# A change to a kernel

A Trainium2 kernel in raw Bass. Each change is traced through the code before it is run; then its result is given, and at the end why.

## The inputs

From the reference program:

~~~python
kernel_name = 'mk_gnn_preln_d1_gnn_r16_673c24'
~~~

The reference program's inputs, by name, type and shape:

~~~text
x: float32 [1024, 512]
src: int32 [16384]
dst: int32 [16384]
L0_gnn_cond: float32 [16, 256, 512]
L0_gnn_bn_w: float32 [512]
L0_gnn_bn_b: float32 [512]
L0_gnn_gcn_in_w: float32 [512, 512]
L0_gnn_gcn_in_b: float32 [512]
L0_gnn_gcn_out_w: float32 [512, 512]
L0_gnn_gcn_out_b: float32 [512]
L0_gnn_Wq: float32 [4, 512, 512]
L0_gnn_Wk: float32 [4, 512, 512]
L0_gnn_Wv: float32 [4, 512, 512]
L0_gnn_Wo: float32 [4, 512, 512]
L0_gnn_ln2_w: float32 [4, 512]
L0_gnn_ln2_b: float32 [4, 512]
L0_gnn_ln3_w: float32 [4, 512]
L0_gnn_ln3_b: float32 [4, 512]
L0_gnn_geglu_w: float32 [4, 512, 4096]
L0_gnn_geglu_b: float32 [4, 4096]
L0_gnn_ffo_w: float32 [4, 2048, 512]
L0_gnn_ffo_b: float32 [4, 512]
~~~

## The kernel

This version passes the check below. Parts that the changes do not touch are left out, as marked.

~~~python
import concourse.bass as bass
from concourse import mybir
from contextlib import ExitStack
def gnn_preln_kernel(
    nc: bass.Bass,
    x: bass.AP,
    src: bass.AP,
    dst: bass.AP,
    condT: bass.AP,
    pieces: bass.AP,
    cols: bass.AP,
    rows: bass.AP,
    out: bass.AP,
):
# ... lines 15 to 24 left out
    NT, KC = N // P, D // P
    GROUPS = condT.shape[0]
    M = condT.shape[3] // 2
    PAIRS = 4
# ... lines 29 to 32 left out
    UNITS = GROUPS * PAIRS
    MG = 8
    PIECES = 4 * MG
# ... lines 36 to 41 stand in the diff
    SET_PIECES = [DOWN_PIECE[q] + 1 + c for q in range(MG - 1) for c in range(2)]
    FIRST_ORDER = (0, 1, 2, 3, 8, 9, 4, 5, 6, 7)
    COL = {"bn_w": 0, "bn_b": 4, "ln2_w": 8, "ln2_b": 24, "ln3_w": 40, "ln3_b": 56, "geglu_b": 72}
# ... lines 45 to 50 left out
    G_FIRST, G_STEP = 15, 14
# ... lines 52 to 60 left out
    with ExitStack() as ctx:
        def sb(name, shape, dt, where=ctx):
            return where.enter_context(nc.sbuf_tensor(name, shape, dt))
        def sem(name):
            return ctx.enter_context(nc.semaphore(name))
        stage = sb("stage", [P, 2, 1024], f32)
        o_full = sb("o_full", [P, PAIRS, P], f32)
# ... lines 68 to 110 left out
        (oT_hi, oT_lo), (sums_s,) = overlay(
            [("oT_hi", [P, PAIRS, P], f32r), ("oT_lo", [P, PAIRS, P], f32r)],
            [("sums_s", [P, 4, 256], f32)])
        (h,), (oh_s, oh_d, iota0, iota1, shift, minus, before, ones16, ind, ge, per_col, need_row), (_, raw0) = overlay(
            [("h", [P, NT, D], f32)],
            [("oh_s", [P, RING, P], f16), ("oh_d", [P, RING, HALF], f16), ("iota0", [P, SLOTS + 1], f16),
             ("iota1", [P, HALF], f16), ("shift", [P, HALF], f16), ("minus", [P, P], f16),
             ("before", [P, P], f16), ("ones16", [P, P], f16), ("ind", [P, NT, P], f16),
             ("ge", [P, SLOTS], f16), ("per_col", [P, NT], f16), ("need_row", [P, P], f16)],
# ... lines 120 to 204 left out
        ps = ctx.enter_context(nc.psum_tensor("ps", [P, 8, 512], f32))
# ... lines 206 to 241 left out
        w_hi_ok, w_ok = sem("w_hi_ok"), sem("w_ok")
# ... lines 243 to 252 left out
        o_hi_ok, o_ok, wo_mm, h_att, z3_ok, h_bias = (sem("o_hi_ok"), sem("o_ok"), sem("wo_mm"),
                                                      sem("h_att"), sem("z3_ok"), sem("h_bias"))
        t3_mm, full3_ok, x3_hi_ok, x3_ok = sem("t3_mm"), sem("full3_ok"), sem("x3_hi_ok"), sem("x3_ok")
        u_mm, gel_ok, ff_ok, f_hi_ok, f_ok, ffo_mm, h_ffo = (
            sem("u_mm"), sem("gel_ok"), sem("ff_ok"), sem("f_hi_ok"), sem("f_ok"), sem("ffo_mm"),
            sem("h_ffo"))
# ... lines 259 to 265 stand in the diff
            eng.sem_inc(waited, 1)
        def bits(ap):
            return ap.bitcast(f32)
# ... lines 269 to 277 left out
        def set_piece(q, c):
            return DOWN_PIECE[q - 1] + 1 + c
        def set_place(part, c):
            return (wg_hi, wg_lo)[part][:, 1 - c].rearrange("p k v n -> p (k v n)")[:, 0:7 * 256]\
                .rearrange("p (b n) -> p b n", n=256)
# ... lines 283 to 292 stand in the diff
                    4: (xT3_hi, xT3_lo)[part][1][:, 0:2, :]}[n]
        def x_block(n, tiles):
            row, col = {11: (0, 0), 12: (0, 1), 21: (1, 0), 22: (1, 1)}[n]
            return z3[:, 4 * col + tiles.start:4 * col + tiles.stop, 256 * row:256 * row + 256]
# ... lines 297 to 299 left out
            return t_place(part, n)[:, :, tiles.start * P:tiles.stop * P].rearrange("p k (t n) -> p t k n", n=P)
        def t_whole(n, tiles):
            return t_sum(n, tiles).rearrange("p t (k n) -> p t k n", n=P)
# ... lines 303 to 309 stand in the diff
            sp.dma_start(ends_i[:, 1, :], dst).then_inc(ends_in, 16)
            for half in range(2):
                r = slice(half * NT // 2, (half + 1) * NT // 2)
# ... lines 313 to 315 left out
            def piece(n, slot, first=False):
                if not first:
                    sp.wait_ge(w_ok, n - 1)
                sp.dma_start(stage[:, slot, :], pieces[FIRST_ORDER[n]]).then_inc(stage_in[slot], 16)
# ... lines 320 to 331 left out
            for n in range(7, FIRST_PIECES):
                piece(n, n % 2)
            sp.wait_ge(w_ok, FIRST_PIECES)
            def load_raw(g):
                sp.dma_start(stage[:, :, :].rearrange("p a n -> p (a n)"),
# ... lines 337 to 341 left out
            with sp.Fori(0, L) as l:
# ... lines 343 to 346 left out
                def load_piece(r, at):
                    sp.wait_ge(w_ok, FIRST_PIECES + PIECES * l + r - 1)
                    sp.dma_start(stage[:, r % 2, :], pieces[FIRST_PIECES + PIECES * l + at])                      .then_inc(stage_in[r % 2], 16)
# ... lines 350 to 353 left out
                def load_set(q, c):
                    r = set_piece(q, c)
                    place = stage[:, r % 2, :].rearrange("p (b k n) -> p b k n", b=4, k=2)
                    sp.wait_ge(w_ok, FIRST_PIECES + PIECES * l + r - 1)
                    for v in range(2):
                        part = pieces[bass.ds(FIRST_PIECES + PIECES * l + 4 * q - 1, 2)]                            .rearrange("r p (k v n) -> p r k v n", k=2, v=2)[:, :, :, v, c * P:(c + 1) * P]
                        for row in range(2):
                            sp.dma_start(place[:, (1 + row, 3 * row)[v]], part[:, row]).then_inc(set_in[c], 16)
# ... lines 362 to 372 left out
                sp.wait_ge(w_ok, FIRST_PIECES + PIECES * l + DOWN_PIECE[MG - 1] + 1)
# ... lines 374 to 377 left out
                sp.wait_ge(w_ok, FIRST_PIECES + PIECES * l + PIECES)
# ... lines 379 to 381 left out
            sp.wait_ge(w_ok, FIRST_PIECES + PIECES * L)
# ... lines 383 to 393 left out
        def _(pool):
            pool.sem_inc(f_ok, 2)
            pool.sem_inc(x3_ok, 2)
# ... lines 397 to 415 left out
            def rsqrt(k):
                wait_apart(pool, ln, 2 * k + 2)
                pool.tensor_scalar(veps[:, :], mv[:, 1:2], EPS, None, ALU.add).then_inc(rs, 1)
                pool.wait_ge(rs, 2 * k + 1)
                pool.tensor_tensor(rstd[:, :], veps[:, :], mhalf[:, 0:1], ALU.pow).then_inc(rs, 1)
            def w_low(n, slot, hi, lo):
                pool.wait_ge(w_hi_ok, n + 1)
                pool.tensor_tensor(lo, stage[:, slot, :], bits(hi), ALU.subtract).then_inc(w_ok, 1)
            pool.wait_ge(d5_ok, 1)
            pool.wait_ge(iota_ok, 1)
            pool.tensor_tensor(d_low[:, :, :], d5[:, 0, :].unsqueeze(2).broadcast_to([P, CHUNKS, 32]),
                               iota0[:, 0:32].unsqueeze(1).broadcast_to([P, CHUNKS, 32]),
                               ALU.subtract).then_inc(d_low_ok, 1)
            for half in range(2):
                part = slice(half * NT // 2, (half + 1) * NT // 2)
                pool.wait_ge(x_ln, NT * half + NT)
                pool.tensor_scalar(x_veps[:, part], x_mv[:, part, 1], EPS, None, ALU.add).then_inc(x_rs, 1)
# ... lines 433 to 435 left out
                pool.tensor_tensor(x_nm[:, part], x_mv[:, part, 0], x_rstd[:, part], ALU.mult).then_inc(x_rs, 1)
                pool.wait_ge(x_rs, 4 * half + 3)
                pool.tensor_scalar(x_nm[:, part], x_nm[:, part], -1.0, None, ALU.mult).then_inc(x_rs, 1)
# ... lines 439 to 441 left out
            pool.tensor_scalar(x_veps[:, 0:KC], x_mv[:, 0:KC, 1], EPS, None, ALU.add).then_inc(b_rs, 1)
# ... lines 443 to 446 left out
            def zero_q():
                pool.memset(bits(qbd_hi[:, :, :, :]), 0.0).then_inc(qb_zero, 1)
                pool.memset(bits(qbd_lo[:, :, :, :]), 0.0).then_inc(qb_zero, 1)
# ... lines 450 to 457 left out
            with pool.Fori(0, L) as l:
                norm0 = 2 * NT * l
                def x2_low(g):
                    pool.wait_ge(x2_hi_ok, GROUPS * l + g + 1)
                    pool.tensor_tensor(xT2_lo[:, :, :].rearrange("p k n -> p (k n)"), full[:, 0, :],
                                       bits(xT2_hi[:, :, :].rearrange("p k n -> p (k n)")),
                                       ALU.subtract).then_inc(x2_ok, 1)
# ... lines 465 to 470 left out
                def x3_low(t):
                    r = slice(t % 4 * P, (t % 4 + 1) * P)
                    pool.wait_ge(x3_hi_ok, NT * l + t + 1)
                    for ks in (slice(0, 2), slice(2, KC)):
                        last = pool.tensor_tensor(xT3_lo[t // 4][:, ks, r],
                                                  z3[:, t, :].rearrange("p (k n) -> p k n", n=P)[:, ks, :],
                                                  bits(xT3_hi[t // 4][:, ks, r]), ALU.subtract)
                    last.then_inc(x3_ok, 1)
                def f_low(q, s, half, c):
                    pool.wait_ge(f_hi_ok, 32 * l + 4 * q + s + 1)
                    pool.tensor_tensor(f_lo[q % 2][:, c, half * HALF:(half + 1) * HALF], ff[:, s % 2, :],
                                       bits(f_hi[q % 2][:, c, half * HALF:(half + 1) * HALF]),
                                       ALU.subtract).then_inc(f_ok, 1)
                def down_low(q):
                    r = DOWN_PIECE[q]
                    w_low(FIRST_PIECES + PIECES * l + r, r % 2, down_place(0, q), down_place(1, q))
                def ahead_low(m):
                    r = AHEAD_PIECE[m]
                    w_low(FIRST_PIECES + PIECES * l + r, r % 2, attn_place(0, m // 2, m % 2), attn_place(1, m // 2, m % 2))
# ... lines 490 to 517 stand in the diff
                    f_low(q, 3, 0, 1)
                    if q + 1 < MG:
                        set_low(q + 1, 1)
# ... lines 521 to 523 left out
                wait_apart(pool, f_ok, 2 + 32 * l + 32)
# ... lines 525 to 530 left out
        def _(act):
            def w_high(n, slot, place):
                wait_apart(act, stage_in[slot], 8 * n + (16 if slot == 0 else 8))
                act.activation(place, stage[:, slot, :], ACT.Copy).then_inc(w_hi_ok, 1)
            def cond_high(n, slot, part, raw):
                act.activation(cond_hi[slot][:, 2 * part:2 * part + 2, :].rearrange("p k n -> p (k n)"), raw[:, part, :],
                               ACT.Copy).then_inc(c_hi, 1)
            act.wait_ge(col_mm, 1)
            act.activation(per_col[:, :], ps[:, 0, 0:NT], ACT.Copy).then_inc(col_ok, 1)
            act.activation(deg[:, :], ps[:, 0, 0:NT], ACT.Copy).then_inc(col_ok, 1)
# ... lines 541 to 546 left out
            act.activation(need[0:NT, :], ps[0:NT, 1, 0:1], ACT.Copy, scale=1.0 / P, bias=(P - 1) / 2 / P)\
                .then_inc(need_ok, 1)
            act.wait_ge(need_ok, 1)
            act.activation(need[0:NT, :], need[0:NT, :], ACT.Copy, bias=ROUND).then_inc(need_ok, 1)
# ... lines 551 to 560 left out
            def z1_of(t):
                act.wait_ge(x_rs, 4)
                act.activation(z1[:, t, :], x1[:, t, :], ACT.Identity, scale=x_rstd[:, t:t + 1],
                               bias=x_nm[:, t:t + 1]).then_inc(x0_ok, 1)
# ... lines 565 to 569 left out
            def y_high(k):
                act.wait_ge(bn_ok, 3)
                act.activation(yT_hi[:, k, :], x0T[:, k, :], ACT.Identity, scale=bn[:, k:k + 1],
                               bias=bn[:, KC + k:KC + k + 1]).then_inc(y_hi, 1)
            def y_by_scalar(k):
                act.activation(y_place(k), x0T[:, k, :], ACT.Identity, scale=bn[:, k:k + 1],
                               bias=bn[:, KC + k:KC + k + 1]).then_inc(y_far, 1)
            def xs_high(use, t):
                act.wait_ge(xs_ok, NT * use + t + 1)
                act.activation(xs_hi[:, t, :], xs_of(use, t), ACT.Copy).then_inc(xs_hi_ok, 1)
# ... lines 580 to 584 left out
            def sign(c):
                if c >= RING:
                    act.wait_ge(oh_used, c - RING + 1)
                act.activation(oh_d[:, c % RING, 0:SLOTS + 1], iota0[:, :], ACT.Sign, scale=-1.0,
                               bias=chunk[:, c:c + 1])\
# ... lines 590 to 610 left out
            for t in range(NT):
                first = G_FIRST + 1 + G_STEP * t
# ... lines 613 to 668 left out
            with act.Fori(0, L) as l:
                def raw_here(n):
                    wait_apart(act, raw_in, 16 * GROUPS * l + 16 * n + 16)
                def v_high(u, mc, slot, bank=V_BANK):
                    act.wait_ge(v_mm, u + 1)
                    act.activation(v_hi[:, slot, mc, :], ps[:, bank, :], ACT.Copy).then_inc(v_hi_ok, 1)
                def k_high(u):
                    act.wait_ge(k_mm, u + 1)
                    act.activation(kT_hi[:, :], ps[:, K_BANK, :], ACT.Copy).then_inc(k_hi_ok, 1)
# ... lines 678 to 681 left out
                def q_copy(g):
                    act.wait_ge(q_mm, g + 1)
                    act.activation(q_sb[:, :], ps[:, Y_BANK, :], ACT.Copy, scale=Q_SCALE).then_inc(q_ok, 1)
# ... lines 685 to 692 left out
                def o_high(g):
                    act.wait_ge(o_part_ok, 2 + PAIRS * g + PAIRS)
                    act.activation(oT_hi[:, :, :], o_full[:, :, :], ACT.Copy).then_inc(o_hi_ok, 1)
                def x3_high(t):
                    wait_apart(act, t3_mm, NT * l + t + 1)
                    for k in range(KC):
                        last = act.activation(z3[:, t, k * P:(k + 1) * P],
                                              ps[:, T3_BANK[t], k * P:(k + 1) * P], ACT.Identity,
                                              scale=cols_sb[:, bass.ds(COL["ln3_w"] + KC * l + k, 1)],
                                              bias=cols_sb[:, bass.ds(COL["ln3_b"] + KC * l + k, 1)])
# ... lines 703 to 707 left out
                def piece_high(r, place):
                    wait_apart(act, stage_in[r % 2], 16 * (FIRST_PIECES // 2 + LOADS * l + loads(r)))
                    act.activation(place, stage[:, r % 2, :], ACT.Copy).then_inc(w_hi_ok, 1)
                def up_high(r):
                    piece_high(r, up_place(0, 0, r))
                def unit(u, g, p, par, last=False, first=False, opens_last=False):
# ... lines 714 to 717 left out
                    for b in range(2):
                        e = act.activation(pe_[:, b, :], ps[:, S_BANK, b * M:(b + 1) * M], ACT.Exp,
                                           bias=nmx[:, b:b + 1], accum_out=rsum[:, b:b + 1])
# ... lines 721 to 731 left out
                    if p == 0 and not first:
# ... lines 733 to 740 left out
                    act.activation(pT[:, :, 0, :], ps[:, T_BANK, :].rearrange("p (c n) -> p c n", n=P),
                                   ACT.Copy)\
# ... lines 743 to 753 left out
                def body(g, par, last=False, ahead=True):
                    u, gg = UNITS * l + PAIRS * g, GROUPS * l + g
                    for p in range(1, 4):
                        unit(u + p, gg, p, par, last)
                        if ahead and p == 2:
                            raw_here(g + 2)
                            cond_high(g + 2, par, 0, stage)
                        if ahead and p == 3:
# ... lines 762 to 774 stand in the diff
                q_high(GROUPS * l)
                unit(UNITS * l, GROUPS * l, 0, 0, first=True)
# ... lines 777 to 780 left out
                body(GROUPS - 1, 1, last=True, ahead=False)
                o_high(GROUPS * l + GROUPS - 1)
# ... lines 783 to 789 stand in the diff
                    r = DOWN_PIECE[q]
                    piece_high(r, down_place(0, q))
                def ahead_high(m):
                    r = AHEAD_PIECE[m]
                    piece_high(r, attn_place(0, m // 2, m % 2))
# ... lines 795 to 809 stand in the diff
                        act.wait_ge(wo_mm, GROUPS * l + GROUPS)
                    act.wait_ge(t_ok, 8 * l + 4 * part + {1: 1, 3: 2, 2: 3}[n])
# ... lines 812 to 818 stand in the diff
                    if q == 1 and s == 0:
                        act.wait_ge(t_lo_ok, 7 * l + 7)
# ... lines 821 to 865 stand in the diff
                    if q + 1 < MG:
                        sums_high(q + 1, 0)
                    f_high(q, 2, 1, 1)
                    set_gelu(q, 1, 1)
                    f_high(q, 3, 0, 1)
# ... lines 871 to 879 stand in the diff
                for m in range(5, 8):
                    ahead_high(m)
            act.wait_ge(w_ok, FIRST_PIECES + PIECES * L)
            act.wait_ge(c_lo, 2 * GROUPS * L + 2)
            for t in range(NT):
                act.wait_ge(hT_mm, t + 1)
                act.activation(yT_hi[:, :, t * P:(t + 1) * P],
                               ps[:, t, :].rearrange("p (k n) -> p k n", n=P), ACT.Copy).then_inc(y_hi, 1)
            act.wait_ge(at_in, 16)
            for t in range(NT):
                act.activation(at_hi[:, t, :], at16b[:, t, :], ACT.Copy, bias=FLUSHES * MID_LOW)\
# ... lines 891 to 896 left out
            for t in range(NT):
                act.wait_ge(res_in[t // (NT // 2)], 16)
                act.activation(z_end(t), x_end(t), ACT.Identity, scale=x_rstd[:, t:t + 1], bias=x_nm[:, t:t + 1])\
                    .then_inc(x_end_ok, 1)
        @block.vector
        def _(dve):
# ... lines 903 to 931 left out
            dve.tensor_scalar(pay_half[:, :, 1], ends_i[:, 1, :], 1.0, -0.5, ALU.add, ALU.mult).then_inc(pay_ok, 1)
            dve.tensor_scalar(pay_half[:, :, 0], low_i[:, :], -0.5, None, ALU.mult).then_inc(pay_ok, 1)
            dve.tensor_scalar(lane_of, iota1[:, 0:P], P + 0.5, None, ALU.subtract).then_inc(pay_ok, 1)
# ... lines 935 to 956 left out
            dve.tensor_reduce(pos, pos_in.rearrange("p b c -> p c b"), AX.X, ALU.add).then_inc(pos_ok, 1)
            dve.wait_ge(pos_ok, 2)
            dve.tensor_scalar(chunk_up, pos, 1.0 / P, ROUND, ALU.mult, ALU.add).then_inc(pos_ok, 1)
            dve.wait_ge(pos_ok, 3)
            dve.tensor_scalar(chunk[:, :], chunk_up, ROUND, 0.5, ALU.subtract, ALU.add).then_inc(pos_ok, 1)
            dve.wait_ge(pos_ok, 4)
            dve.scalar_tensor_tensor(lane[:, :], chunk[:, :], -float(P), pos, ALU.mult, ALU.add).then_inc(pos_ok, 1)
# ... lines 964 to 997 left out
            def cond_low(n, slot, part, raw):
                wait_apart(dve, c_hi, 2 * n + part + 1)
                place = slice(2 * part, 2 * part + 2)
                dve.tensor_tensor(cond_lo[slot][:, place, :].rearrange("p k n -> p (k n)"), raw[:, part, :],
                                  bits(cond_hi[slot][:, place, :].rearrange("p k n -> p (k n)")), ALU.subtract)\
                    .then_inc(c_lo, 1)
# ... lines 1004 to 1226 left out
            with dve.Fori(0, L) as l:
# ... lines 1228 to 1315 left out
                def residual(g, k):
                    dve.wait_ge(wo_mm, GROUPS * l + g + 1)
                    dve.tensor_tensor(h[:, g, :], h[:, g, :], ps[:, Y_BANK, :], ALU.add).then_inc(h_att, 1)
                    wait_apart(dve, h_att, GROUPS * l + g + 2)
                    norm_stats(k, [h[:, g, :]])
                def z3_of(g, k):
                    norm_wait(k)
                    dve.tensor_scalar(z3[:, g, :], h[:, g, :], mv[:, 0:1], rstd[:, 0:1],
                                      ALU.subtract, ALU.mult).then_inc(z3_ok, 1)
                    if not (isinstance(g, int) and g >= NT - 2):
                        add_bias(g)
                def add_bias(g):
                    dve.wait_ge(z3_ok, GROUPS * l + g + 1)
                    dve.tensor_tensor(h[:, g, :], h[:, g, :], bias_row[:, :], ALU.add).then_inc(h_bias, 1)
                def up_low(r):
                    n = FIRST_PIECES + PIECES * l + r
                    wait_apart(dve, w_hi_ok, n + 1)
                    dve.tensor_tensor(up_place(1, 0, r), stage[:, r, :], bits(up_place(0, 0, r)), ALU.subtract)\
                        .then_inc(w_ok, 1)
                def x2_low(g):
                    dve.wait_ge(x2_hi_ok, g + 1)
                    dve.tensor_tensor(xT2_lo[:, :, :].rearrange("p k n -> p (k n)"), full[:, 0, :],
                                      bits(xT2_hi[:, :, :].rearrange("p k n -> p (k n)")),
                                      ALU.subtract).then_inc(x2_ok, 1)
                def x3_low(t):
                    r = slice(t % 4 * P, (t % 4 + 1) * P)
                    wait_apart(dve, x3_hi_ok, NT * l + t + 1)
                    wait_apart(dve, x3_ok, 2 + NT * l + t)
                    dve.tensor_tensor(xT3_lo[t // 4][:, :, r], z3[:, t, :].rearrange("p (k n) -> p k n", n=P),
                                      bits(xT3_hi[t // 4][:, :, r]), ALU.subtract).then_inc(x3_ok, 1)
                def body(g, par, last=False, ahead=True):
# ... lines 1347 to 1349 left out
                    if ahead:
                        cond_low(GROUPS * l + g + 2, par, 0, stage)
                    if not last:
                        unit(u + 4, gg + 1, 0, 1 - par, t=g + 1)
                        if ahead:
                            cond_low(GROUPS * l + g + 2, par, 1, stage)
                    else:
                        o_part(u + 3, 3)
                        x3_low(5)
                        o_low(gg)
                x2_full(GROUPS * l)
# ... lines 1361 to 1369 stand in the diff
                unit(UNITS * l, GROUPS * l, 0, 0, first=True)
                dve.wait_ge(row_in, 16 * l + 32)
                body(0, 0)
# ... lines 1373 to 1378 left out
                def value_bias(q, c):
                    return cols_sb[:, bass.ds(COL["geglu_b"] + 32 * l + 2 * q + c, 1)]
                def mlp_step(s):
                    n = 32 * l + s
                    dve.wait_ge(f_ok, n + 1)
                    dve.wait_ge(gel_ok, n + 1)
                    dve.scalar_tensor_tensor(ff[:, s % 2, :], ps[:, step_bank(0, 0, s, 0), :], value_bias(0, s % 2),
                                             gel[:, s % 2, :], ALU.add, ALU.mult).then_inc(ff_ok, 1)
                def t_sums(part, which):
                    for n in which:
                        a, b, after = {1: (12, 11, 0), 3: (22, 12, 0), 2: (22, 11, 1), 4: (21, 22, 3)}[n]
                        wait_apart(dve, x3_ok, 2 + NT * l + (NT - 1, NT)[part])
                        if after:
                            dve.wait_ge(t_ok, 8 * l + 4 * part + after)
                        dve.tensor_tensor(t_sum(n, T_TILES[part]), x_block(a, T_TILES[part]), x_block(b, T_TILES[part]),
                                          ALU.subtract).then_inc(t_ok, 1)
                def t_low(n, part):
                    wait_apart(dve, t_hi_ok, 7 * l + 3 * part + {1: 1, 3: 2, 2: 3}[n])
                    dve.tensor_tensor(t_split(1, n, T_TILES[part]), t_whole(n, T_TILES[part]),
                                      bits(t_split(0, n, T_TILES[part])), ALU.subtract).then_inc(t_lo_ok, 1)
                def t4_low():
                    wait_apart(dve, t_hi_ok, 7 * l + 7)
# ... lines 1401 to 1407 stand in the diff
                    wait_apart(dve, set_in[c], 64 * ((MG - 1) * l + q))
                    dve.wait_ge(w_ok, FIRST_PIECES + PIECES * l + before_it + 1)
                    dve.tensor_tensor(s1, a21, a22, ALU.add).then_inc(s_ok, 1)
                    dve.tensor_tensor(s3, a11, a21, ALU.subtract).then_inc(s_ok, 1)
                    dve.wait_ge(s_ok, 4 * n + 1)
                    dve.tensor_tensor(s2, s1, a11, ALU.subtract).then_inc(s_ok, 1)
# ... lines 1414 to 1420 stand in the diff
                    dve.tensor_tensor(pre, ps[:, y, :], pre, ALU.add).then_inc(sum_ok, 1)
                    dve.wait_ge(block_mm, 7 * n + 3)
                    dve.wait_ge(sum_ok, 5 * n + 1)
                    dve.tensor_tensor(pre_5, ps[:, z, :], pre, ALU.add).then_inc(sum_ok, 1)
                    dve.wait_ge(block_mm, 7 * n + 4)
# ... lines 1426 to 1445 stand in the diff
                        dve.wait_ge(ffo_mm, 64 * l + 8 * q + t + 1)
                        dve.tensor_tensor(h[:, t, :], h[:, t, :], ps[:, down_bank(q, t), :], ALU.add)\
                            .then_inc(h_ffo, 1)
                        if q == MG - 1 and t == 1:
                            wait_apart(dve, h_ffo, 64 * l + 64 - NT + 1)
                            norm_stats(norm0 + 2 * NT, [h[:, 0, :]])
                add_bias(NT - 2)
                x3_low(NT - 2)
                t_sums(0, (1,))
                residual(NT - 1, norm0 + 2 * NT - 1)
# ... lines 1456 to 1478 stand in the diff
                        set_last(q, 0)
                    set_first(q, 1)
# ... lines 1481 to 1493 stand in the diff
            for t in range(NT):
                dve.wait_ge(y_hi, KC + t + 1)
                y_end = slice(t * P, (t + 1) * P)
                dve.tensor_tensor(yT_lo[:, :, y_end], ps[:, t, :].rearrange("p (k n) -> p k n", n=P),
                                  bits(yT_hi[:, :, y_end]), ALU.subtract).then_inc(y_lo, 1)
            gcn_end()
        @block.tensor
        def _(pe):
            def product(bank, steps, first=True, last=True):
                n = len(steps)
                for i, (l_hi, l_lo, r_hi, r_lo) in enumerate(steps):
                    pe.matmul(bank, l_hi, r_hi, start=(first and i == 0), stop=False)
                    pe.matmul(bank, l_hi, r_lo, start=False, stop=False)
                    end = pe.matmul(bank, l_lo, r_hi, start=False, stop=(last and i == n - 1))
# ... lines 1508 to 1545 left out
            for c in range(CHUNKS):
# ... lines 1547 to 1567 left out
                if c in range(G_FIRST, G_FIRST + G_STEP * NT, G_STEP):
                    t = (c - G_FIRST) // G_STEP
                    if t == 0:
                        pe.wait_ge(y_lo, KC)
                        pe.wait_ge(w_ok, 2)
# ... lines 1573 to 1681 left out
            with pe.Fori(0, L) as l:
# ... lines 1683 to 1732 left out
                def q_product(g, first=False):
                    pe.wait_ge(x2_ok, g + 1)
                    if not first:
# ... lines 1736 to 1747 left out
                def t3(t):
                    pe.wait_ge(z3_ok, NT * l + t + 1)
# ... lines 1750 to 1759 left out
                                     xT3_hi[half][:, k, r], xT3_lo[half][:, k, r]) for k in range(KC)])
                def mlp_step(j, a, s):
# ... lines 1762 to 1768 stand in the diff
                        pe.matmul(ps[:, bank, :], hi[:, a, r], moving[0][:, n, :], start=(first and n == 0), stop=False,
                                  skip_group_check=True)
                        pe.matmul(ps[:, bank, :], hi[:, a, r], moving[1][:, n, :], start=False, stop=False,
# ... lines 1772 to 1805 stand in the diff
                    if not (first or last and p == 3):
                        k_product(u + 1, (p + 1) % 4, par if p < 3 else 1 - par)
# ... lines 1808 to 1813 left out
                    if p == 3 and last:
                        pe.wait_ge(w_ok, FIRST_PIECES + PIECES * l + 2)
                        pe.wait_ge(x3_ok, 2 + NT * l + 2)
                        mlp_product(0, 0, 0, 0, slice(0, 2 * P))
                    if not first:
# ... lines 1819 to 1842 left out
                    if p == 3 and last:
                        t3(5)
                        pe.wait_ge(x3_ok, 2 + NT * l + 4)
# ... lines 1846 to 1854 left out
                pe.wait_ge(w_ok, PIECES * l + FIRST_PIECES)
# ... lines 1856 to 1860 left out
                q_product(GROUPS * l, first=True)
# ... lines 1862 to 1867 left out
                unit(UNITS * l, GROUPS * l, 0, 0, first=True)
# ... lines 1869 to 1875 left out
                def down_product(q):
                    pe.wait_ge(w_ok, FIRST_PIECES + PIECES * l + DOWN_PIECE[q] + 1)
                    pe.wait_ge(f_ok, 2 + 32 * l + 4 * q + 4)
# ... lines 1879 to 1886 stand in the diff
                                                            for c in range(2)]).then_inc(ffo_mm, 1)
                pe.wait_ge(o_part_ok, 2 + UNITS * l + UNITS - 1)
                t3(6)
                mlp_product(0, 0, 0, 1, slice(2 * P, HALF)).then_inc(u_mm, 1)
# ... lines 1891 to 1893 left out
                mlp_product(0, 0, 1, 1).then_inc(u_mm, 1)
                t3(7)
                pe.wait_ge(x3_ok, 2 + NT * l + 6)
                mlp_product(0, 0, 2, 0, slice(0, 2 * P))
                pe.wait_ge(ff_ok, 32 * l + 1)
                mlp_product(0, 0, 2, 1, slice(0, 2 * P))
                pe.wait_ge(x3_ok, 2 + NT * l + NT)
# ... lines 1901 to 1911 stand in the diff
                    last = pe.transpose(ps[:, t, k * P:(k + 1) * P], h[:, t, k * P:(k + 1) * P], ident[:, :])
                last.then_inc(hT_mm, 1)
            pe.wait_ge(w_ok, FIRST_PIECES + PIECES * L)
# ... lines 1915 to 1955 left out
~~~

## The check

Each version is built for the chip and then run in the instruction-level simulator with its race detector on. The run must end, and the outputs must be finite and agree with the reference within bounds. A version can fail by a data race, a semaphore race, a deadlock, NaN or inf, wrong values, a read of memory that it has not written, or a refusal by the build. The simulator fills memory that was never written with NaN and refuses most reads of bytes that still belong to an earlier tile.

## Change 1, to the kernel above

~~~diff
--- before.py
+++ after.py
@@ -36,6 +36,7 @@
     FIRST_PIECES = 10
     SETS = 2 * (MG - 1)
     A11, A12, A22, S1, S2, S3, S4 = range(7)
+    A21 = S1
     DOWN_PIECE = [2, 6, 10, 14, 18, 22, 25, 28]
     AHEAD_PIECE = [5, 9, 13, 17, 21, 29, 30, 31]
     LOADS = (PIECES - SETS) // 2
@@ -259,7 +260,7 @@
         block_mm, p1_ok, sum_ok, s_ok, a_hi_ok = (sem("block_mm"), sem("p1_ok"), sem("sum_ok"), sem("s_ok"),
                                                   sem("a_hi_ok"))
         set_in = [sem("set_in0"), sem("set_in1")]
-        t_ok, t_hi_ok, t_lo_ok = sem("t_ok"), sem("t_hi_ok"), sem("t_lo_ok")
+        t_ok, t_hi_ok, t_lo_ok, x12_mm = sem("t_ok"), sem("t_hi_ok"), sem("t_lo_ok"), sem("x12_mm")
         block = ctx.enter_context(nc.Block())
         def wait_apart(eng, on, value):
             eng.wait_ge(on, value)
@@ -283,10 +284,13 @@
         def loads(r):
             others = [n for n in range(r + 1) if n % 2 == r % 2 and n not in SET_PIECES]
             return len(others)
+        def short_set(l, q, c):
+            return (SETS - 1) * l + 2 * (q - 1) + c - 1
         def set_banks(q, c):
             return range(0, 4) if (q + c) % 2 == 0 else range(4, 8)
         def down_bank(q, t):
-            return 4 + t % 4 if q % 2 == 0 or q == MG - 1 else t % 4
+            c = t // 4 if q < MG - 1 else 1 - t // 4
+            return set_banks(min(q + 1, MG - 1), c)[t % 4]
         def t_place(part, n):
             w = (w_hi, w_lo)[part]
             return {1: w[:, 3, 0:2, :], 2: w[:, 3, 2:4, :], 3: w[:, 2, 2:4, :],
@@ -303,7 +307,6 @@
         T_TILES = (slice(0, 3), slice(3, 4))
         pre = full[:, 0, :]
         pre_5 = full[:, 1, :]
-        value = o_full[:, :, :].rearrange("p a n -> p (a n)")
         @block.sync
         def _(sp):
             sp.dma_start(ends_i[:, 0, :], src).then_inc(ends_in, 16)
@@ -490,28 +493,39 @@
                 def set_low(q, c):
                     r = set_piece(q, c)
                     hi, lo = set_place(0, c), set_place(1, c)
+                    full_set = (q, c) == (1, 0)
+                    if not full_set:
+                        pool.wait_ge(s_ok, 4 * (short_set(l, q, c) + 1))
                     pool.wait_ge(a_hi_ok, SETS * l + 2 * (q - 1) + c + 1)
                     pool.tensor_tensor(lo[:, 0:3, :], stage[:, r % 2, 256:1024].rearrange("p (b n) -> p b n", n=256),
                                        bits(hi[:, 0:3, :]), ALU.subtract)
                     pool.wait_ge(w_hi_ok, FIRST_PIECES + PIECES * l + r + 1)
-                    pool.tensor_tensor(lo[:, 3:7, :], sums_s[:, :, :], bits(hi[:, 3:7, :]), ALU.subtract).then_inc(w_ok, 1)
+                    if full_set:
+                        pool.tensor_tensor(lo[:, A21, :], stage[:, r % 2, 0:256], bits(hi[:, A21, :]),
+                                           ALU.subtract).then_inc(w_ok, 1)
+                    else:
+                        pool.tensor_tensor(lo[:, 3:7, :], sums_s[:, :, :], bits(hi[:, 3:7, :]),
+                                           ALU.subtract).then_inc(w_ok, 1)
                 x3_low(0)
                 x3_low(1)
                 rsqrt(norm0 + 2 * NT - 2)
                 rsqrt(norm0 + 2 * NT - 1)
-                pool.wait_ge(z3_ok, NT * l + NT)
+                wait_apart(pool, x3_ok, 2 + NT * l + NT)
                 down_low(0)
+                set_low(1, 0)
                 f_low(0, 0, 0, 0)
                 f_low(0, 1, 0, 1)
-                set_low(1, 0)
                 f_low(0, 2, 1, 0)
                 f_low(0, 3, 1, 1)
                 set_low(1, 1)
                 ahead_low(0)
                 for q in range(1, MG):
-                    down_low(q)
+                    if q > 1:
+                        down_low(q)
                     f_low(q, 0, 1, 0)
                     f_low(q, 1, 0, 0)
+                    if q == 1:
+                        down_low(q)
                     if q + 1 < MG:
                         set_low(q + 1, 0)
                     f_low(q, 2, 1, 1)
@@ -762,13 +776,13 @@
                             cond_high(g + 2, par, 1, stage)
                     if not last:
                         unit(u + 4, gg + 1, 0, 1 - par, opens_last=isinstance(g, int) and g == GROUPS - 2)
-                raw_here(1)
-                for part in range(2):
-                    cond_high(1, 1, part, stage)
                 v_high(UNITS * l, 0, 0, V_BANK)
                 x2_high(GROUPS * l)
                 v_high(UNITS * l + 1, 1, 0, V_BANK + 1)
                 k_high(UNITS * l)
+                raw_here(1)
+                for part in range(2):
+                    cond_high(1, 1, part, stage)
                 q_copy(GROUPS * l)
                 v_high(UNITS * l + 2, 2, 0, V_BANK + 2)
                 act.wait_ge(qb_zero, 2 * l + 2)
@@ -783,7 +797,7 @@
                 def gate_bias(q, c):
                     return cols_sb[:, bass.ds(COL["geglu_b"] + 32 * l + 16 + 2 * q + c, 1)]
                 def gelu(s):
-                    wait_apart(act, u_mm, 4 * l + s + 1)
+                    wait_apart(act, u_mm, 6 * l + s + 1)
                     act.activation(gel[:, s % 2, :], ps[:, step_bank(0, 0, s, 1), :], ACT.Gelu,
                                    bias=gate_bias(0, s % 2)).then_inc(gel_ok, 1)
                 def down_high(q):
@@ -795,15 +809,20 @@
                 def blocks_high(q, c):
                     r = set_piece(q, c)
                     wait_apart(act, set_in[c], 64 * ((MG - 1) * l + q))
-                    if q > 1:
-                        act.wait_ge(block_mm, 7 * (SETS * l + 2 * (q - 2) + c + 1))
+                    if (q, c) == (2, 0):
+                        act.wait_ge(u_mm, 6 * l + 6)
+                    elif q > 1:
+                        act.wait_ge(block_mm, 7 * (short_set(l, q - 1, c) + 1))
                     elif c:
-                        act.wait_ge(u_mm, 4 * l + 4)
+                        act.wait_ge(u_mm, 6 * l + 4)
                     act.activation(set_place(0, c)[:, 0:3, :],
                                    stage[:, r % 2, 256:1024].rearrange("p (b n) -> p b n", n=256), ACT.Copy)\
                         .then_inc(a_hi_ok, 1)
+                def a21_high():
+                    act.activation(set_place(0, 0)[:, A21, :], stage[:, set_piece(1, 0) % 2, 0:256], ACT.Copy)\
+                        .then_inc(w_hi_ok, 1)
                 def sums_high(q, c):
-                    act.wait_ge(s_ok, 4 * (SETS * l + 2 * (q - 1) + c + 1))
+                    act.wait_ge(s_ok, 4 * (short_set(l, q, c) + 1))
                     act.activation(set_place(0, c)[:, 3:7, :], sums_s[:, :, :], ACT.Copy).then_inc(w_hi_ok, 1)
                 def t_high(n, part):
                     if (n, part) == (1, 0):
@@ -812,7 +831,7 @@
                     act.activation(t_split(0, n, T_TILES[part]), t_whole(n, T_TILES[part]), ACT.Copy).then_inc(t_hi_ok, 1)
                 def t4_high():
                     act.wait_ge(t_ok, 8 * l + 8)
-                    act.wait_ge(u_mm, 4 * l + 4)
+                    act.wait_ge(x12_mm, l + 1)
                     act.activation(t_split(0, 4, slice(0, 4)), t_whole(4, slice(0, 4)), ACT.Copy).then_inc(t_hi_ok, 1)
                 def f_high(q, s, half, c):
                     act.wait_ge(ff_ok, 32 * l + 4 * q + s + 1)
@@ -821,45 +840,55 @@
                     act.activation(f_hi[q % 2][:, c, half * HALF:(half + 1) * HALF], ff[:, s % 2, :], ACT.Copy)\
                         .then_inc(f_hi_ok, 1)
                 def p1_copy(q, c):
-                    n = SETS * l + 2 * (q - 1) + c
+                    n = short_set(l, q, c)
                     wait_apart(act, block_mm, 7 * n + 1)
                     act.activation(pre, ps[:, set_banks(q, c)[0], :], ACT.Copy).then_inc(p1_ok, 1)
                 def set_gelu(q, c, e):
-                    n = SETS * l + 2 * (q - 1) + c
+                    n = short_set(l, q, c)
                     wait_apart(act, sum_ok, 5 * n + (3, 5)[e])
                     act.activation(gel[:, e, :], gel[:, e, :], ACT.Gelu, bias=gate_bias(q, c)).then_inc(gel_ok, 1)
+                def full_gelu(e):
+                    x, y, z, v = set_banks(1, 0)
+                    wait_apart(act, u_mm, 6 * l + 5 + e)
+                    act.activation(gel[:, e, :], ps[:, (v, y)[e], :], ACT.Gelu, bias=gate_bias(1, 0)).then_inc(gel_ok, 1)
                 x3_high(6)
                 gelu(0)
                 down_high(0)
                 t_high(1, 0)
+                blocks_high(1, 0)
+                a21_high()
                 t_high(3, 0)
                 x3_high(7)
                 f_high(0, 0, 0, 0)
+                gelu(1)
                 t_high(2, 0)
-                gelu(1)
-                blocks_high(1, 0)
                 f_high(0, 1, 0, 1)
                 for n in (1, 3, 2):
                     t_high(n, 1)
-                sums_high(1, 0)
                 gelu(2)
                 f_high(0, 2, 1, 0)
                 gelu(3)
+                blocks_high(1, 1)
+                sums_high(1, 1)
+                f_high(0, 3, 1, 1)
                 t4_high()
-                f_high(0, 3, 1, 1)
-                blocks_high(1, 1)
-                p1_copy(1, 0)
-                sums_high(1, 1)
                 ahead_high(0)
                 for q in range(1, MG):
                     if q > 1:
                         p1_copy(q, 0)
-                    down_high(q)
-                    set_gelu(q, 0, 0)
+                        down_high(q)
+                        set_gelu(q, 0, 0)
+                    else:
+                        full_gelu(0)
                     f_high(q, 0, 1, 0)
-                    set_gelu(q, 0, 1)
+                    if q > 1:
+                        set_gelu(q, 0, 1)
+                    else:
+                        full_gelu(1)
                     p1_copy(q, 1)
                     f_high(q, 1, 0, 0)
+                    if q == 1:
+                        down_high(q)
                     if q + 1 < MG:
                         blocks_high(q + 1, 0)
                     set_gelu(q, 1, 0)
@@ -871,9 +900,9 @@
                     if q + 1 < MG:
                         blocks_high(q + 1, 1)
                         sums_high(q + 1, 1)
-                    if q < 5:
+                    if 1 <= q < 5:
                         ahead_high(q)
-                act.wait_ge(block_mm, 7 * SETS * l + 7 * SETS)
+                act.wait_ge(block_mm, 7 * (short_set(l, MG - 1, 1) + 1))
                 raw_here(GROUPS)
                 for part in range(2):
                     cond_high(GROUPS, 0, part, stage)
@@ -1361,9 +1390,9 @@
                 v_low(UNITS * l, 0, 0, V_BANK)
                 x2_low(GROUPS * l)
                 v_low(UNITS * l + 1, 1, 0, V_BANK + 1)
-                cond_low(GROUPS * l + 1, 1, 0, stage)
                 k_low(UNITS * l)
-                cond_low(GROUPS * l + 1, 1, 1, stage)
+                for part in range(2):
+                    cond_low(GROUPS * l + 1, 1, part, stage)
                 v_low(UNITS * l + 2, 2, 0, V_BANK + 2)
                 q_low(GROUPS * l)
                 maxima(UNITS * l)
@@ -1401,7 +1430,7 @@
                     dve.tensor_tensor(t_split(1, 4, slice(0, 4)), t_whole(4, slice(0, 4)),
                                       bits(t_split(0, 4, slice(0, 4))), ALU.subtract).then_inc(t_lo_ok, 1)
                 def weight_sums(q, c):
-                    r, n = set_piece(q, c), SETS * l + 2 * (q - 1) + c
+                    r, n = set_piece(q, c), short_set(l, q, c)
                     a21, a11, a12, a22 = (stage[:, r % 2, 256 * m:256 * m + 256] for m in range(4))
                     s1, s2, s3, s4 = (sums_s[:, m, :] for m in range(4))
                     before_it = set_piece(q, 0) if c else set_piece(q - 1, 1) if q > 1 else 0
@@ -1414,7 +1443,7 @@
                     dve.wait_ge(s_ok, 4 * n + 3)
                     dve.tensor_tensor(s4, a12, s2, ALU.subtract).then_inc(s_ok, 1)
                 def set_first(q, c):
-                    n = SETS * l + 2 * (q - 1) + c
+                    n = short_set(l, q, c)
                     x, y, z, v = set_banks(q, c)
                     wait_apart(dve, block_mm, 7 * n + 2)
                     dve.wait_ge(p1_ok, n + 1)
@@ -1426,20 +1455,27 @@
                     dve.wait_ge(sum_ok, 5 * n + 2)
                     dve.tensor_tensor(gel[:, 0, :], ps[:, v, :], pre_5, ALU.add).then_inc(sum_ok, 1)
                 def set_last(q, c):
-                    n, e = SETS * l + 2 * (q - 1) + c, 32 * l + 4 * q + 2 * c
+                    n, e = short_set(l, q, c), 32 * l + 4 * q + 2 * c
                     x, y, z, v = set_banks(q, c)
                     wait_apart(dve, block_mm, 7 * n + 6)
-                    dve.scalar_tensor_tensor(value, ps[:, z, :], value_bias(q, c), pre, ALU.add, ALU.add)\
+                    dve.scalar_tensor_tensor(ps[:, z, :], ps[:, z, :], value_bias(q, c), pre, ALU.add, ALU.add)\
                         .then_inc(sum_ok, 1)
                     dve.wait_ge(f_ok, e + 1)
                     dve.wait_ge(gel_ok, e + 1)
                     dve.wait_ge(sum_ok, 5 * n + 4)
-                    dve.tensor_tensor(ff[:, 0, :], value, gel[:, 0, :], ALU.mult).then_inc(ff_ok, 1)
+                    dve.tensor_tensor(ff[:, 0, :], ps[:, z, :], gel[:, 0, :], ALU.mult).then_inc(ff_ok, 1)
                     dve.wait_ge(block_mm, 7 * n + 7)
                     dve.tensor_tensor(gel[:, 1, :], ps[:, v, :], pre, ALU.add).then_inc(sum_ok, 1)
                     dve.wait_ge(f_ok, e + 2)
                     dve.wait_ge(gel_ok, e + 2)
                     dve.scalar_tensor_tensor(ff[:, 1, :], ps[:, x, :], value_bias(q, c), gel[:, 1, :],
+                                             ALU.add, ALU.mult).then_inc(ff_ok, 1)
+                def full_set(e):
+                    x, y, z, v = set_banks(1, 0)
+                    n = 32 * l + 4 + e
+                    dve.wait_ge(f_ok, n + 1)
+                    dve.wait_ge(gel_ok, n + 1)
+                    dve.scalar_tensor_tensor(ff[:, e, :], ps[:, (z, x)[e], :], value_bias(1, 0), gel[:, e, :],
                                              ALU.add, ALU.mult).then_inc(ff_ok, 1)
                 def add_down(q, tiles):
                     for t in tiles:
@@ -1456,23 +1492,22 @@
                 t_sums(0, (3,))
                 z3_of(NT - 1, norm0 + 2 * NT - 1)
                 mlp_step(0)
+                t_low(1, 0)
                 t_sums(0, (2, 4))
-                t_low(1, 0)
                 x3_low(NT - 1)
-                t_low(3, 0)
                 mlp_step(1)
                 t_sums(1, (1, 3, 2, 4))
+                t_low(3, 0)
                 t_low(2, 0)
-                weight_sums(1, 0)
+                mlp_step(2)
+                weight_sums(1, 1)
                 for n in (1, 3, 2):
                     t_low(n, 1)
-                mlp_step(2)
                 add_bias(NT - 1)
                 mlp_step(3)
                 t4_low()
-                set_first(1, 0)
-                weight_sums(1, 1)
-                set_last(1, 0)
+                for e in range(2):
+                    full_set(e)
                 for q in range(1, MG):
                     if q > 1:
                         set_first(q, 0)
@@ -1481,13 +1516,13 @@
                     if q + 1 < MG:
                         weight_sums(q + 1, 0)
                     set_last(q, 1)
-                    add_down(q - 1, range(2))
+                    add_down(q - 1, range(3))
                     if q + 1 < MG:
                         weight_sums(q + 1, 1)
                     else:
                         for part in range(2):
                             cond_low(GROUPS * l + GROUPS, 0, part, stage)
-                    add_down(q - 1, range(2, NT))
+                    add_down(q - 1, range(3, NT))
                 add_down(MG - 1, range(NT))
                 wait_apart(dve, h_ffo, 64 * l + 64)
                 z2_of(0, norm0 + 2 * NT, z2_first)
@@ -1762,7 +1797,7 @@
                     pe.wait_ge(ff_ok, 32 * l + 8 * j + 4 * a + s - 1)
                     mlp_product(j, a, s, 0)
                     mlp_product(j, a, s, 1).then_inc(u_mm, 1)
-                def block_product(bank, a, c, moving, first=True):
+                def block_steps(bank, a, c, moving, first=True):
                     hi, lo = set_place(0, c), set_place(1, c)
                     for n in range(2):
                         r = slice(n * P, (n + 1) * P)
@@ -1772,34 +1807,52 @@
                                   skip_group_check=True)
                         last = pe.matmul(ps[:, bank, :], lo[:, a, r], moving[0][:, n, :], start=False, stop=(n == 1),
                                          skip_group_check=True)
-                    last.then_inc(block_mm, 1)
+                    return last
+                def block_product(bank, a, c, moving, first=True):
+                    block_steps(bank, a, c, moving, first).then_inc(block_mm, 1)
                 def moving_t(n):
                     return t_place(0, n), t_place(1, n)
                 def moving_x(n):
-                    row, col = {11: (0, 0), 21: (1, 0), 22: (1, 1)}[n]
+                    row, col = {11: (0, 0), 12: (0, 1), 21: (1, 0), 22: (1, 1)}[n]
                     return xT3_hi[col][:, 2 * row:2 * row + 2, :], xT3_lo[col][:, 2 * row:2 * row + 2, :]
+                def full_product():
+                    x, y, z, v = set_banks(1, 0)
+                    pe.wait_ge(w_ok, FIRST_PIECES + PIECES * l + set_piece(1, 0) + 1)
+                    block_steps(z, A11, 0, moving_x(12))
+                    block_steps(v, A21, 0, moving_x(12)).then_inc(x12_mm, 1)
+                    block_steps(z, A12, 0, moving_x(22), first=False)
+                    block_steps(v, A22, 0, moving_x(22), first=False).then_inc(u_mm, 1)
+                    block_steps(x, A11, 0, moving_x(11))
+                    block_steps(y, A21, 0, moving_x(11))
+                    block_steps(x, A12, 0, moving_x(21), first=False)
+                    block_steps(y, A22, 0, moving_x(21), first=False).then_inc(u_mm, 1)
                 def set_product(q, c):
-                    n = SETS * l + 2 * (q - 1) + c
+                    n = short_set(l, q, c)
                     x, y, z, v = set_banks(q, c)
+                    def bank_free(i):
+                        if q > 1 and c == 0:
+                            pe.wait_ge(h_ffo, 64 * l + 8 * (q - 2) + 5 + i)
                     pe.wait_ge(w_ok, FIRST_PIECES + PIECES * l + set_piece(q, c) + 1)
-                    if c == 0 and q > 1:
-                        pe.wait_ge(ff_ok, 32 * l + 4 * q)
-                    elif q > 1:
-                        pe.wait_ge(h_ffo, 64 * l + 8 * (q - 1))
-                    elif c:
+                    if q == 1:
                         pe.wait_ge(ff_ok, 32 * l + 4)
+                    elif (q, c) == (2, 0):
+                        pe.wait_ge(ff_ok, 32 * l + 8)
+                    bank_free(0)
                     block_product(x, A11, c, moving_x(11))
-                    if (q, c) == (1, 0):
+                    if q == 1:
                         pe.wait_ge(t_lo_ok, 7 * l + 6)
+                    bank_free(1)
                     block_product(y, S2, c, moving_t(2))
+                    bank_free(2)
                     block_product(z, S1, c, moving_t(1))
+                    bank_free(3)
                     block_product(v, S3, c, moving_t(3))
                     pe.wait_ge(p1_ok, n + 1)
                     block_product(x, A12, c, moving_x(21), first=False)
                     pe.wait_ge(sum_ok, 5 * n + 2)
                     block_product(z, S4, c, moving_x(22), first=False)
                     pe.wait_ge(sum_ok, 5 * n + 3)
-                    if (q, c) == (1, 0):
+                    if q == 1:
                         pe.wait_ge(t_lo_ok, 7 * l + 7)
                     block_product(v, A22, c, moving_t(4), first=False)
                 def unit(u, g, p, par, last=False, first=False, opens_last=False, group0=False):
@@ -1879,8 +1932,10 @@
                     if q < MG - 1:
                         pe.wait_ge(ff_ok, 32 * l + 4 * q + 6)
                     for t in range(NT):
-                        if t >= 4 or q == MG - 1:
-                            pe.wait_ge(h_ffo, 64 * l + 8 * q + t - 3)
+                        if q == MG - 1 and t < 4:
+                            pe.wait_ge(h_ffo, 64 * l + 8 * q - 3 + t)
+                        elif q < MG - 1 and t == 4:
+                            pe.wait_ge(ff_ok, 32 * l + 4 * q + 8)
                         r = slice(t * P, (t + 1) * P)
                         product(ps[:, down_bank(q, t), :], [(f_hi[q % 2][:, c, r], f_lo[q % 2][:, c, r],
                                                              wf_hi[:, q % 2, c, :], wf_lo[:, q % 2, c, :])
@@ -1901,11 +1956,15 @@
                 mlp_product(0, 0, 2, 0, slice(2 * P, HALF))
                 mlp_product(0, 0, 2, 1, slice(2 * P, HALF)).then_inc(u_mm, 1)
                 mlp_step(0, 0, 3)
-                for q in range(1, MG):
+                full_product()
+                set_product(1, 1)
+                down_product(0)
+                for q in range(2, MG):
                     for c in range(2):
                         set_product(q, c)
                     down_product(q - 1)
                 down_product(MG - 1)
+                pe.wait_ge(h_ffo, 64 * l + 64 - 4)
             for t in range(NT):
                 pe.wait_ge(h_ffo, 64 * L - NT + t + 1)
                 for k in range(KC):
~~~

### Trace

1. Hunks in order.
- A21 = S1 (slot 3).
- Semaphore `x12_mm` added.
- `short_set`; `down_bank` rewritten over `set_banks`; `value` (on `o_full`) dropped.
- Pool: `set_low` gains an `s_ok` wait and an A21 form; `z3_ok` wait becomes `x3_ok`; `set_low(1,0)` moves earlier, `down_low(1)` later.
- Act: first raw/cond split moves after `k_high`; `u_mm` is 6 per layer; `blocks_high`, `a21_high`, `full_gelu`, new order.
- DVE: `cond_low` moved, `short_set` numbering, product sum kept in `ps[:, z, :]`, `full_set`, new order, `add_down` split 3/5.
- PE: `block_steps`, `full_product`, `bank_free`, new `down_product` waits, a closing `h_ffo` wait.

2. Numbering. `short_set` gives (1,1)=0, (2,0)=1, ..., (7,1)=12, and 13 for the next layer's (1,1). `SETS - 1` = 13, so it is gapless. `block_mm` 7, `sum_ok` 5, `s_ok` 4 and `p1_ok` 1 per short set follow. `a_hi_ok` keeps 14 per layer, because `blocks_high(1, 0)` still runs. `u_mm` gets 4 steps plus 2 from `full_product`: 6.

3. Is piece order kept for `w_hi_ok` and `w_ok`? Act: down 0 (2), a21 (3), sums 1,1 (4), ahead 0 (5), down 1 (6), sums 2,0 (7). Pool: down 2, set 3, set 4, ahead 5, down 6, set 7. Both match the indices.

4. Is the full product the right arithmetic? The load puts A21, A11, A12, A22 at columns 0, 256, 512, 768; `hi[:, 0:3]` takes 256:1024 and A21 takes 0:256. Banks for (1,0) are x,y,z,v = 4,5,6,7. z = A11·X12 + A12·X22 and v = A21·X12 + A22·X22 serve token half 1; x and y serve half 0. `full_gelu` takes `(v, y)[e]`, `full_set` takes `(z, x)[e]`, and `f_high(1, 0, 1, 0)` stores half 1 first. These agree. Each bank opens with `first=True` and continues with `first=False`.

5. T4 lies on `xT3[1][:, 0:2]`, which is X12. Could it overwrite early? The two X12 products come first, the second with `.then_inc(x12_mm, 1)`, and `t4_high` does `act.wait_ge(x12_mm, l + 1)`. The Trainium skill's TensorE page says matmuls complete in program order, so earlier X12 readers are covered too. `t4_low` follows through `t_hi_ok`.

6. Are banks 4-7 free for `full_product`? It follows `mlp_step(0, 0, 3)`, which waits `ff_ok` 32l+2, so steps 0 and 1 are read. Steps 2 and 3: the earlier set (1,0) wrote these banks with no order behind steps 2 and 3 on the DVE, so those steps sit elsewhere; `step_bank` itself is left out. The last T3 bank: `w_ok` +4 comes from the pool after `x3_ok` 2+NT·l+NT, hence after `x3_high(7)`.

7. Early `blocks_high(1, 0)` writes `wg_hi[:, 1]`. The steps use `up_place(…, 0, …)`, and the old code had no `u_mm` wait here either. `t_high(1, 0)` ahead of it waits for `wo_mm` GROUPS·l+GROUPS, so attention products are finished. The overlay of `wg_hi` is left out.

8. Startup cycle? Act reaches `a21_high` needing `w_ok` +1 and +2 for its loads, `t_ok` 1 and `u_mm` 1. Then `t_high(3, 0)` needs `t_ok` 2, and `x3_high(7)` needs `z3_ok`. DVE issues `t_sums` 1 and 3, z3, `mlp_step(0)`, `t_low(1, 0)`, sums 2 and 4, `x3_low(7)`; each act partner lies earlier. Pool then takes down 0, set 1,0 and `f_low(0, 0)`. `mlp_step(2)` wants `f_ok` 32l+3, which is 2 plus that one. `weight_sums(1, 1)` wants `w_ok` +4 and its DMA, which wants +3. No cycle.

9. `sums_s` and stage reuse. `set_low(1, 1)` waits `s_ok` 4 and `w_hi_ok` +5 before `w_ok` +5 frees slot 0. `weight_sums(2, 0)` waits `w_ok` +5. The old DVE read of set (1,0) is gone, so slot 1 needs only act and pool, both behind `w_ok` +4.

10. `gel` and `ff`. `full_gelu(0)` follows `f_high(0, 3, 1, 1)`, which waits `ff_ok` 32l+4, so steps 2 and 3 have read `gel`. `full_set(0)` waits `f_ok` 32l+5 (three lows done, `ff[0]` free) and `gel_ok` 5; e=1 waits 6 and 6. Set (1,1) then has e = 32l+6 and waits 7 and 8. Closed.

11. `ps[:, z, :]` as both input and output: fp32, one PSUM tensor input, the other operand `pre` in SBUF; legal by the skill's PSUM page. It waits `block_mm` 7n+6, after the last z matmul; PE's seventh product is on v, another bank. The re-read waits `sum_ok` 5n+4.

12. Down banks. down(0): t 0-3 in 4-7, t 4-7 in 0-3. The first four need full set 1,0 read: `ff_ok` 32l+6. From t=4 the wait is 32l+8, set (1,1) finished. For a middle q=3: banks of set (4,0), `ff_ok` 32l+18, which is its second step; then 32l+20. q=7: t<4 lies on set_banks(7,1), held by down(6) tiles 4+t; count 48+5+t = 53+t equals 64-8-3+t. t≥4 lies under down(6) tiles 0-3, counts at most 52, already passed.

13. `set_product(q, 0)` shares banks with set (q-1,1) and down(q-2) tiles 4-7. `bank_free(i)` waits 8(q-2)+5+i, exactly tile 4+i. The DVE runs `set_last(q-1, 1)` before those adds, and its queue is strict FIFO with a pipeline flush between ops, so the set's reads are over. `set_product(q, 1)` has no wait of its own. Is it exposed? Its banks hold down(q-2) tiles 0-3, and the same PE queue already passed count 8(q-2)+8 at `bank_free(3)`. Closed for q=2 and q=7 alike.

14. Weight places: `blocks_high(2, 0)` waits `u_mm` 6l+6; (2,1) waits `block_mm` 7, the end of set (1,1). `down_high(q)`, q≥2, follows `p1_copy(q, 0)`, whose matmul follows down(q-2).

15. `add_down(q-1)` needs down(q-1), which needs only `ff_ok` 4q+4, given by `set_last(q, 1)` ahead of it on the DVE. No cycle.

16. Attention opening: act and DVE shift group 1's split behind `k_high`/`k_low` in the same way. Part 1 of the old `cond_low` already came after `k_low`, so k products cannot need the full split. The PE waits there are left out.

17. Layer end: the final wait 64l+60 equals the old last wait, with the last four adds again in banks 4-7. After the loop, hT tile 4+i waits 61+i of the last layer, its own bank's add.

18. No fault found. The riskiest new access is T4 over X12, closed by `act.wait_ge(x12_mm, l + 1)`; next is set (q,1) without a bank wait, closed by `bank_free(3)`. What remains open is the overlay under `wg_hi[:, 1]` and left-out counts. The forecast is that the version passes.

Verdict before the run: it passes the check (chance of passing: 77 in 100).

### Result

The version passed the check. It also gave the right result on a Trainium2 chip.

## Why change 1 passed

A near version deadlocked:

~~~text
DeadlockException: Deadlock detected!
simulate(): machine quiescent with 42 timeline(s) still parked — deadlock:
  core 0 I-11800: parked on SemWait { wait: SyncWait { sync_type: semaphore, id: 230, ant_name: Some("ff_ok"), wait_mode: sem_ge_reg, wait_value: None, wait_reg: Some("PE_tmp_11705") }, receive_overhead_ns: 29 }
  core
~~~

From that version to this one:

~~~diff
--- before.py
+++ after.py
@@ -1935,5 +1935,5 @@
                         if q == MG - 1 and t < 4:
                             pe.wait_ge(h_ffo, 64 * l + 8 * q - 3 + t)
-                        elif t == 4:
+                        elif q < MG - 1 and t == 4:
                             pe.wait_ge(ff_ok, 32 * l + 4 * q + 8)
                         r = slice(t * P, (t + 1) * P)
~~~

The change could most easily have broken in `down_product`, at the last slice. `pe.wait_ge(ff_ok, 32 * l + 4 * q + 8)` holds down tiles 4 to 7 until set (q+1, 1) has left its banks. For q=6 the value is 32l+32, exactly what a layer supplies: four `mlp_step`, two `full_set`, two from set (1,1), 24 from q=2 to 7.

For q=7 it would be 32l+36. The near version's bare `elif t == 4` asks for that, and its message shows a parked wait on `ff_ok` with register `PE_tmp_11705`. The value is not printed, so q=7 in the first layer, 36 against 32, is the likely pair. DVE can give no more: `add_down(MG - 1, range(NT))` waits `ffo_mm` for tile 4 onward, which the parked PE has not issued. `q < MG - 1 and` removes that wait.

Nothing is lost: q=7 tiles 4 to 7 use banks 4 to 7, last held by down(6) tiles 0 to 3, counts 49 to 52, and PE has passed 56 at t=3.

The rule, from the code and the message: a wait must not exceed what can be posted before it.

The trace in hindsight. Step 12 decided the bank side: it shows that q=7 tiles 4 to 7 need no further wait. It did not count `ff_ok` against its 32 per layer, so the hang that the guard prevents was not named. Step 15 is false in "which needs only `ff_ok` 4q+4": `down_product(q - 1)` also waits `w_ok` at `DOWN_PIECE[q - 1] + 1` and `f_ok` at 2+32l+4q. Steps 6, 7 and 16 rested on left-out lines (`step_bank`, the overlay under `wg_hi`, PE waits) and on inference from the earlier order. The pass settles those doubts for the simulator, and the right result on the chip agrees for that run.

To carry over. When a wait written for every slice is derived from the next slice's output, compute its value for the last slice and compare it with the total increments posted before that point; then check which earlier wait already frees the last slice's banks.
